# A change to a kernel

A Trainium2 kernel in Tile for eight cores. Each change is traced through the code before it is run; then its result is given, and at the end why.

## The inputs

From the reference program:

~~~python
kernel_name = 'mk_cond_seq_d2_seqx_r4_610567'
~~~

The reference program's inputs, by name, type and shape, before any split over the cores:

~~~text
x: bfloat16 [8, 256, 288]
cond_1152: bfloat16 [8, 288]
L0_cond_qkv_w: bfloat16 [288, 864]
L0_cond_qkv_b: bfloat16 [864]
L0_cond_proj_w: bfloat16 [288, 288]
L0_cond_proj_b: bfloat16 [288]
L0_cond_fc1_w: bfloat16 [288, 1152]
L0_cond_fc1_b: bfloat16 [1152]
L0_cond_fc2_w: bfloat16 [1152, 288]
L0_cond_fc2_b: bfloat16 [288]
L0_cond_ada_w: bfloat16 [288, 1728]
L0_cond_ada_b: bfloat16 [1728]
L1_cond_g1: bfloat16 [1]
L1_cond_g2: bfloat16 [1]
L1_cond_qkv_w: bfloat16 [864, 288]
L1_cond_qkv_b: bfloat16 [864]
L1_cond_qg: bfloat16 [1]
L1_cond_kg: bfloat16 [1]
L1_cond_proj_w: bfloat16 [288, 288]
L1_cond_proj_b: bfloat16 [288]
L1_cond_fc1_w: bfloat16 [1152, 288]
L1_cond_fc1_b: bfloat16 [1152]
L1_cond_fc2_w: bfloat16 [288, 1152]
L1_cond_fc2_b: bfloat16 [288]
L1_cond_ada_w: bfloat16 [1728, 288]
L1_cond_ada_b: bfloat16 [1728]
~~~

## The kernel

This version passes the check below. Parts that the changes do not touch are left out, as marked.

~~~python
import math
from contextlib import ExitStack
import concourse.tile as tile
import concourse.bass as bass
from concourse import mybir
from concourse.masks import make_identity
from concourse.replica_groups import get_cc_xor_peer_info
dt = mybir.dt
A = mybir.ActivationFunctionType
O = mybir.AluOpType
X = mybir.AxisListType.X
BF = dt.bfloat16
F32 = dt.float32
D = 288
H = 16
DH = 18
GROUPS = [list(range(8))]
def input_shard_spec():
    b = ("core_a", "core_b", "hbm")
    return {
        "x": (b, None, None),
        "L1_cond_qkv_w": (b, None),
        "L1_cond_proj_w": (b, None),
        "L1_cond_ada_w": (b, None),
        "L1_cond_ada_b": (b,),
    }
def view(base, *dims):
    return bass.AP(tensor=base.tensor, offset=base.offset, ap=[list(base.ap[0])] + [list(d) for d in dims])
def kernel(tc, ins, outs):
    nc = tc.nc
    V, S, T, G = nc.vector, nc.scalar, nc.tensor, nc.gpsimd
    def preload(name):
        return tc.keep_in_program_order(S.preload_act_table_set(name)).ins
    KC = (96, 96, 97)
    with tc.sbuf_pool(name="cst", bufs=1) as cst, \
# ... lines 36 to 38 left out
         tc.tile_pool(name="drm", bufs=1, space=bass.MemoryType.DRAM) as drm, \
         tc.psum_pool(name="pm", bufs=2) as pm, \
         tc.psum_pool(name="pv", bufs=2) as pv:
        ident = cst.tile([128, 128], BF, name="ident")
        make_identity(nc, ident[:])
        own = cst.tile([8, 9], BF, name="own")
# ... lines 45 to 47 left out
        S.preload_act_table_set("natural_log_exp_and_others")
        def rows96(t, src, lo=0, hi=None, eng=nc.sync):
            eng.dma_start(out=t[0:96, :, lo:hi], in_=src.rearrange("(c p) d -> p c d", p=96)[:, :, lo:hi])
        def row(dst, src, eng=nc.sync):
            eng.dma_start(out=dst, in_=src[:].unsqueeze(0))
        call = cst.tile([8, D], BF, name="call")
        xbf = act.tile([128, 2, D], BF, name="xbf")
        ada0 = wts.tile([97, 3, 6 * D], BF, name="ada0")
        wqkv0 = wts.tile([97, 3, 3 * D + 16], BF, name="wqkv0")
# ... lines 57 to 64 left out
        sa_ = wts.tile([108, 2, D], BF, name="sa_")
        nc.sync.dma_start(out=sa_[:], in_=ins["L1_cond_ada_w"].rearrange("(c p) d -> p c d", p=108))
        aT1 = wts.tile([97, 3, 216], BF, name="aT1")
        row(aT1[96:97, 2, :], ins["L1_cond_ada_b"])
        sq_ = wts.tile([108, D], BF, name="sq_")
        nc.sync.dma_start(out=sq_[:], in_=ins["L1_cond_qkv_w"][:, :])
        sp_ = wts.tile([36, D], BF, name="sp_")
        nc.sync.dma_start(out=sp_[:], in_=ins["L1_cond_proj_w"][:, :])
        pid = nc.sync.partition_id()
        s1_ = wts.tile([128, 2, D], BF, name="s1_")
        nc.sync.dma_start(out=s1_[:, 0, :], in_=ins["L1_cond_fc1_w"][bass.ds(pid * 128, 128), :])
        nc.sync.dma_start(out=s1_[:, 1, :], in_=ins["L1_cond_fc1_w"][1024:1152, :])
        s2_ = wts.tile([96, 3, 2, 128], BF, name="s2_")
# ... lines 78 to 80 left out
        wp0 = wts.tile([72, 4, D], BF, name="wp0")
# ... lines 82 to 84 left out
        bp0 = wts.tile([1, D], BF, name="bp0")
        row(bp0[:], ins["L0_cond_proj_b"])
        w10 = wts.tile([97, 3, 4 * D], BF, name="w10")
        rows96(w10, ins["L0_cond_fc1_w"], 0, 4 * D)
        row(w10[96:97, 2, :], ins["L0_cond_fc1_b"])
        w20 = wts.tile([128, 9, D], BF, name="w20")
        nc.sync.dma_start(out=w20[:], in_=ins["L0_cond_fc2_w"].rearrange("(c p) d -> p c d", p=128))
        b20 = wts.tile([1, D], BF, name="b20")
        row(b20[:], ins["L0_cond_fc2_b"])
        NR = 272
        wA = wts.tile([97, 8, 3, NR], BF, name="wA")
        for lo, n, nm in ((0, 108, "qkv"), (108, 128, "fc1"), (236, 36, "proj")):
            nc.sync.dma_start(out=wA[96:97, :, 2, lo:lo + n],
                              in_=ins["L1_cond_%s_b" % nm][0:8 * n].rearrange("(o r n) -> o r n", o=1, r=8))
        w18 = wts.tile([97, 3, 128], BF, name="w18")
        row(w18[96:97, 2, :], ins["L1_cond_fc1_b"][1024:1152])
        w2A = wts.tile([128, 8, D], BF, name="w2A")
        w28 = wts.tile([128, D], BF, name="w28")
        b21 = wts.tile([1, D], BF, name="b21")
        row(b21[:], ins["L1_cond_fc2_b"])
        gv = cst.tile([128, 4], BF, name="gv")
        for i, n in enumerate(("g1", "g2", "qg", "kg")):
            nc.sync.dma_start(out=gv[:, i:i + 1], in_=ins["L1_cond_" + n][:].unsqueeze(0).to_broadcast([128, 1]))
        wz = cst.tile([128, 256], BF, name="wz")
        V.memset(wz[:], 0.0)
        epst = cst.tile([128, 1], F32, name="epst")
        V.memset(epst[:], 1e-6)
        mhalf = cst.tile([128, 1], F32, name="mhalf")
        V.memset(mhalf[:], -0.5)
        ln256 = cst.tile([128, 1], F32, name="ln256")
        V.memset(ln256[:], 0.5 * math.log(65536.0))
        ones = cst.tile([96, 128], BF, name="ones")
        V.memset(ones[:], 1.0)
        ones128 = cst.tile([128, 1], BF, name="ones128")
        V.memset(ones128[:], 1.0)
        oh = cst.tile([128, H, 8], BF, name="oh")
        nb = cst.tile([128, 128], BF, name="nb")
# ... lines 122 to 125 left out
        xq = cst.tile([128, 3, 128], BF, name="xq")
# ... lines 127 to 129 left out
        perm = cst.tile([128, 4, 128], BF, name="perm")
# ... lines 131 to 135 left out
        def warm(n, p=None):
            p = pv.tile([128, 256], F32, name="pv") if p is None else p
            for _ in range(n):
                m = tc.keep_in_program_order(T.matmul(p[:], lhsT=wz[:, 0:128], rhs=wz[:], start=True, stop=True))
            return m.ins
        warm(10)
        scA = cst.tile([97, 3, 9], BF, name="scA")
        G.memset(scA[96:97], 1.0)
        with tc.high_priority():
            pt = pm.tile([96, 3, 9], F32, name="pm")
            for c in range(3):
                T.matmul(pt[:, c, :], lhsT=call[:, 96 * c:96 * c + 96], rhs=own[:], start=True, stop=True)
            warmed = warm(8)
            e = cst.tile([96, 3, 9], F32, name="e")
            V.tensor_scalar(e[:], pt[:], -80.0, None, O.max)
            S.activation(e[:], e[:], A.Exp, scale=-1.0)
            V.tensor_scalar(e[:], e[:], 1.0, None, O.add)
            V.reciprocal(e[:], e[:])
            V.tensor_tensor(scA[0:96], pt[:], e[:], O.mult)
        def ada_cols(w, mts, out):
            p = pm.tile([96, 18], F32, name="pm")
            for mt in mts:
                for c in range(3):
                    T.matmul(p[:, mt:mt + 1], lhsT=w[0:KC[c], c, mt * 96:(mt + 1) * 96], rhs=scA[0:KC[c], c, 8:9],
                             start=(c == 0), stop=(c == 2))
            V.tensor_copy(out[:, mts[0]:mts[-1] + 1], p[:, mts[0]:mts[-1] + 1])
        xr = act.tile([128, 2, D], F32, name="xr")
        G.tensor_copy(xr[:], xbf[:])
        def new_hT():
            hT = tmp.tile([97, 3, 256], BF, name="hT", bufs=4)
            G.memset(hT[96:97, 2, :], 1.0)
            return hT
        def norm_first(hT, onep, shift):
            pt = [pm.tile([96, 2, 256], BF, name="pm") for _ in range(2)]
            rs = tmp.tile([128, 2], F32, name="rs2")
            mv = tmp.tile([128, 2, 2], F32, name="mv2")
            for t in range(2):
                st = tmp.tile([128, 6], F32, name="st")
                V.bn_stats(st[:], xbf[:, t, :])
                V.bn_aggr(mv[:, t, :], st[:])
            S.activation(rs[:], mv[:, :, 1], A.Ln, bias=epst[:])
            S.activation(rs[:], rs[:], A.Exp, scale=-0.5)
            for t in range(2):
                xn = tmp.tile([128, D], BF, name="xn")
                V.tensor_scalar(xn[:], xbf[:, t, :], mv[:, t, 0:1], rs[:, t:t + 1], O.subtract, O.mult)
                for c in range(3):
                    T.transpose(pt[c % 2][:, c // 2, 128 * t:128 * t + 128], xn[:, c * 96:(c + 1) * 96], ident[:])
            for c in range(3):
                o = view(hT[0:96, c, 0:1], [128, 2], [8, 8], [64, 2], [1, 8])
                i = view(pt[c % 2][:, c // 2, 0:1], [128, 2], [16, 8], [8, 2], [1, 8])
                if c == 1:
                    S.activation(o, i, A.Identity, scale=onep[:, c:c + 1], bias=shift[:, c:c + 1])
                else:
                    V.tensor_scalar(o, i, onep[:, c:c + 1], shift[:, c:c + 1], O.mult, O.add)
        def norm_T(t, layer, hT, onep, shift, gain=None, act_rs=True, act_c=1):
            xn = tmp.tile([128, D], BF, name="xn")
            rs = tmp.tile([128, 1], F32, name="rs")
            mv = tmp.tile([128, 2], F32, name="mv")
            if layer == 0:
                st = tmp.tile([128, 6], F32, name="st")
                V.bn_stats(st[:], xr[:, t, :])
                V.bn_aggr(mv[:], st[:])
            else:
                sq = tmp.tile([128, D], F32, name="sq")
                S.activation(sq[:], xr[:, t, :], A.Square, accum_out=rs[:])
            yield
            if layer == 0:
                S.activation(rs[:], mv[:, 1:2], A.Ln, bias=epst[:])
                S.activation(rs[:], rs[:], A.Exp, scale=-0.5)
            elif act_rs:
                V.tensor_scalar(rs[:], rs[:], 1e-24, None, O.max)
                S.activation(rs[:], rs[:], A.Ln, scale=65536.0)
                S.activation(rs[:], rs[:], A.Exp, scale=-0.5, bias=ln256[:])
            else:
                G.tensor_scalar(rs[:], rs[:], 1e-24, None, O.max)
                G.tensor_tensor(rs[:], rs[:], mhalf[:], O.pow)
            yield
            if layer == 0:
                V.tensor_scalar(xn[:], xr[:, t, :], mv[:, 0:1], rs[:], O.subtract, O.mult)
            else:
                V.tensor_scalar(xn[:], xr[:, t, :], rs[:], gain, O.mult, O.mult)
            yield
            if act_c is None:
                pt = pm.tile([96, 3, 128], BF, name="pm")
                pc = [pt[:, c, :] for c in range(3)]
            else:
                pt = [pm.tile([96, 2, 128], BF, name="pm") for _ in range(2)]
                pc = [pt[c == act_c][:, c // 2, :] for c in range(3)]
            for c in range(3):
                T.transpose(pc[c], xn[:, c * 96:(c + 1) * 96], ident[:])
            yield
            for c in range(3):
                o, i = hT[0:96, c, 128 * t:128 * t + 128], pc[c]
                if c == act_c:
                    S.activation(o, i, A.Identity, scale=onep[:, c:c + 1], bias=shift[:, c:c + 1])
                else:
                    V.tensor_scalar(o, i, onep[:, c:c + 1], shift[:, c:c + 1], O.mult, O.add)
            yield
        lall = cst.tile([128, 4, 16], F32, name="lall")
        def attn0(pb, hT, wp, bp, safe=False, fill=None):
            qkv = act.tile([128, 3, 4, 4, 64], BF, name="qkv0")
            fill = fill or {}
            def then(k):
                if k in fill:
                    fill[k]()
            def proj(s, ah):
                p = (pv if s == 2 else pb).tile([128, 2, 4, 64], F32, name="pv" if s == 2 else "pb")
                for a in range(2):
                    for c in range(3):
                        for jj in range(4):
                            o = s * D + (8 * ah + 4 * a + jj) * DH
                            rhs = view(hT[0:KC[c], c, 64 * jj:64 * jj + 1], [-128 if jj & 2 else 128, 2],
                                       [-64 if jj & 1 else 64, 2], [1, 64])
                            T.matmul(p[32 * jj:32 * jj + 32, a], lhsT=wqkv0[0:KC[c], c, o:o + 32], rhs=rhs,
                                     start=(c == 0), stop=(c == 2))
                return p
            def evac(cp, p, s, ah):
                cp(qkv[:, s, :, 2 * ah:2 * ah + 2, :].rearrange("p r a c -> p a r c"), p[:])
            def shift(cp, s, lo, hi):
                p = pb.tile([128, 2, 256], F32, name="pb")
                for r in range(lo, hi):
                    T.matmul(p[:, r - lo], lhsT=xq[:, r - 1], rhs=qkv[:, s, r].rearrange("p a c -> p (a c)"),
                             start=True, stop=True)
                cp(qkv[:, s, lo:hi].rearrange("p r a c -> p r (a c)"), p[:, 0:hi - lo])
            evac(V.tensor_copy, proj(1, 0), 1, 0)
            evac(S.copy, proj(1, 1), 1, 1)
# ... lines 262 to 267 left out
            def grp(s, rows, f):
                return view(qkv[rows, s, 0, 0, f:f + 1], [8, 128])
            if safe:
                mx = tmp.tile([128, 128], BF, name="mx")
                V.memset(mx[:], 0.0)
                for f in range(8):
                    for j in range(4):
                        p = pb.tile([128, 128], F32, name="pb")
# ... lines 276 to 280 left out
                pt = pm.tile([128, 128], BF, name="pm")
                T.transpose(pt[:], mx[:], ident[:])
                nmx = tmp.tile([128, 128], BF, name="nmx")
                V.tensor_scalar(nmx[:], pt[:], -1.0, None, O.mult)
            sps, pes = {}, {}
            def mask(ih, j):
                sps[ih, j] = pb.tile([128, 4, 128], F32, name="pb")
                r = slice(32 * j, 32 * j + 8)
                T.matmul(sps[ih, j][:], lhsT=oh[r].rearrange("p a m -> p (a m)"),
                         rhs=nb[r].unsqueeze(1).to_broadcast([8, 4, 128]), start=True, stop=False)
            def score(ih, js):
                for i in range(4):
                    for j in js:
                        r = slice(32 * j, 32 * j + DH)
                        T.matmul(sps[ih, j][:, i, :], lhsT=grp(1, r, 4 * ih + i), rhs=grp(0, r, 4 * ih + i),
                                 start=False, stop=(i == 3 and not safe))
                        if safe:
                            r, g = slice(32 * j, 32 * j + 8), 32 * j + 4 * ih + i
                            T.matmul(sps[ih, j][:, i, :], lhsT=ident[r, g:g + 1].to_broadcast([8, 128]), rhs=nmx[r],
                                     start=False, stop=(i == 3))
                for j in js:
                    pe = tmp.tile([128, 4, 128], BF, name="pe", bufs=8)
                    S.activation(pe[:], sps[ih, j][:], A.Exp, scale=DH ** -0.5)
                    pes[ih, j] = pe
            ve = act.tile([128, 8, 4, DH + 1], BF, name="ve")
# ... lines 306 to 309 left out
            def v_T(ih):
                pt = pm.tile([128, 4, 4, 32], BF, name="pm")
                for i in range(4):
                    T.transpose(pt[:, i].rearrange("p j d -> p (j d)"), grp(2, slice(0, 128), 4 * ih + i), ident[:])
                for r in range(4):
                    rr = slice(32 * r, 32 * r + 32)
                    V.tensor_copy(
                        ve[rr, 4 * ih:4 * ih + 4, :, 0:DH],
                        view(pt[rr, 0, r, 0:1], [128, 4], [-64 if r & 2 else 64, 2], [-32 if r & 1 else 32, 2], [1, DH]))
            for j in range(4):
                mask(0, j)
            then("gate")
            score(0, range(4))
            evac(V.tensor_copy, proj(2, 0), 2, 0)
            evac(V.tensor_copy, proj(2, 1), 2, 1)
# ... lines 325 to 328 left out
            for j in (2, 3):
                mask(1, j)
            score(1, (2, 3))
            v_T(1)
            o = [pv.tile([128, 16, DH + 1], F32, name="pv") for _ in range(2)]
            at = tmp.tile([128, 2, 2, 8, DH], BF, name="at")
            def weigh(ih, j):
                for i in range(4):
                    T.matmul(o[j // 2][:, (j % 2) * 8 + ih * 4 + i, :], lhsT=pes[ih, j][:, i, :],
                             rhs=ve[:, 4 * ih + i, j, :], start=True, stop=True)
            then("warm1")
            for j in range(4):
                weigh(0, j)
            then("gate1")
            for j in range(4):
                weigh(1, j)
            ou = [o[u][:].rearrange("p (b f) d -> p b f d", b=2) for u in range(2)]
            rc = [tmp.tile([128, 2, 8, 1], F32, name="rc") for _ in range(2)]
            for u in range(2):
                V.reciprocal(rc[u][:], ou[u][:, :, :, DH:DH + 1])
            for u in range(2):
                V.tensor_tensor(at[:, :, u], ou[u][:, :, :, 0:DH], rc[u][:].to_broadcast([128, 2, 8, DH]), O.mult)
            for u in range(2):
                V.tensor_copy(lall[:, u].rearrange("p (b f o) -> p b f o", b=2, o=1), ou[u][:, :, :, DH:DH + 1])
            then("cols")
            aT = tmp.tile([72, 4, 256], BF, name="aT0")
            pt = [pm.tile([72, 4, 128], BF, name="pm") for _ in range(2)]
            for u in range(2):
# ... lines 357 to 360 left out
            for b in range(2):
                (V.tensor_copy if b else S.copy)(aT[:, :, 128 * b:128 * b + 128], pt[b][:])
            then("share")
            def out(t):
                p = pv.tile([128, D], F32, name="pv")
                T.matmul(p[:], lhsT=ones[0:1, :], rhs=bp[:], start=True, stop=False)
                for c in range(4):
                    T.matmul(p[:], lhsT=aT[:, c, t * 128:(t + 1) * 128], rhs=wp[:, c, :], start=False, stop=(c == 3))
                V.tensor_tensor(xr[:, t, :], xr[:, t, :], p[:], O.add)
            return out
        qn = act.tile([128, 2, 32, 32], BF, name="qn")
        V.memset(qn[:], 0.0)
        v = act.tile([128, 2, H, DH + 1], BF, name="v1")
        V.memset(v[:, :, :, DH:DH + 1], 1.0)
        def attn1(pb, hT, wp, safe=False, fill=None):
            fill = fill or {}
            def then(k):
                if k in fill:
                    fill[k]()
            qk = act.tile([128, 4, 2, 256], BF, name="qk")
            rn = tmp.tile([128, 2, 32], F32, name="rn")
            p, sq = {}, {}
            def project(t):
                p[t] = [pb.tile([128, 432], F32, name="pb") for _ in range(2)]
                for i in range(2):
                    for c in range(3):
                        T.matmul(p[t][i][:], lhsT=hT[0:KC[c], c, t * 128:(t + 1) * 128],
                                 rhs=wA[0:KC[c], 4 * i:4 * i + 4, c, 0:108], start=(c == 0), stop=(c == 2))
            def squares(t, i):
                if i == 0:
                    sq[t] = tmp.tile([128, 576], F32, name="sqk")
                    S.activation(sq[t][:, 0:432], p[t][0][:], A.Square)
                else:
                    S.activation(sq[t][:, 432:576], p[t][1][:, 0:144], A.Square)
            def values(t):
                S.copy(v[:, t, :, 0:DH], p[t][1][:, 144:432].rearrange("p (h d) -> p h d", h=H))
            def sums(t):
                s3 = sq[t][:].rearrange("p (h d) -> p h d", d=DH)
                V.tensor_reduce(rn[:, t, 0:24], s3[:, 0:24], axis=X, op=O.add)
                V.tensor_reduce(rn[:, t, 24:32], s3[:, 24:32], axis=X, op=O.add)
                V.tensor_scalar(rn[:, t], rn[:, t], 1e-24, None, O.max)
            def lengths(t):
                S.activation(rn[:, t], rn[:, t], A.Ln, scale=65536.0)
                S.activation(rn[:, t], rn[:, t], A.Exp, scale=-0.5, bias=ln256[:])
            def scale(t):
                for i, lo, n in ((0, 0, 16), (0, 16, 8), (1, 24, 8)):
                    x = p[t][i][:, (lo % 24) * DH:(lo % 24 + n) * DH].rearrange("p (h d) -> p h d", d=DH)
                    r = rn[:, t, lo:lo + n].unsqueeze(2).to_broadcast([128, n, DH])
                    if lo == 0:
                        V.scalar_tensor_tensor(qn[:, t, 0:n, 0:DH], x, gs[:, 2:3], r, O.mult, O.mult)
                    else:
                        V.tensor_tensor(qn[:, t, lo:lo + n, 0:DH], x, r, O.mult)
            def qk_T(t, gs_, cp):
                pt = pm.tile([128, len(gs_), 2, 128], BF, name="pm")
                for k, g in enumerate(gs_):
                    for s in range(2):
                        T.transpose(pt[:, k, s], qn[:, t, 16 * s + 4 * g:16 * s + 4 * g + 4, :].rearrange("p h d -> p (h d)"),
                                    ident[:])
                cp(qk[:, gs_[0]:gs_[-1] + 1, :, 128 * t:128 * t + 128], pt[:])
            at = tmp.tile([128, 2, H, DH], BF, name="at")
            aT = tmp.tile([97, 3, 256], BF, name="aT")
            G.memset(aT[96:97, 2, :], 1.0)
            sps = {}
            def score(hp):
                g, j0 = hp // 2, 2 * (hp % 2)
                sp = sps[hp] = ps.tile([128, 2, 2, 256], F32, name="ps")
                for kt in range(2):
                    for j in (j0, j0 + 1):
                        r = slice(32 * j, 32 * j + DH)
                        T.matmul(sp[:, j - j0, kt, :], lhsT=qk[r, g, 1, kt * 128:(kt + 1) * 128], rhs=qk[r, g, 0, :],
                                 start=True, stop=not safe)
                        if safe:
                            rm = slice(32 * j, 32 * j + 4)
                            T.matmul(sp[:, j - j0, kt, :], lhsT=ident[rm, 32 * j + g:32 * j + g + 1].to_broadcast([4, 128]),
                                     rhs=nmx[rm].rearrange("p t q -> p (t q)"), start=False, stop=True)
            project(0)
            yield
            squares(0, 0)
            squares(0, 1)
            yield
            sums(0)
            project(1)
            squares(1, 0)
            lengths(0)
            squares(1, 1)
            sums(1)
            scale(0)
            lengths(1)
            values(0)
            values(1)
            then("wait0")
            qk_T(0, (0, 1), S.copy)
            qk_T(0, (2, 3), S.copy)
            scale(1)
            then("wait1")
            yield
            for g in range(4):
                qk_T(1, (g,), V.tensor_copy)
                if g == 0 and not safe:
                    heads = ExitStack()
                    ps = heads.enter_context(tc.psum_pool(name="ps", bufs=2, reuse_waits="tile"))
                    score(0)
                    score(1)
            then("wait2")
            if safe:
                mx = tmp.tile([128, 2, 128], BF, name="mx1")
                V.memset(mx[:], 0.0)
                for h in range(H):
                    r = slice(32 * (h % 4), 32 * (h % 4) + DH)
                    for t in range(2):
                        pp = pv.tile([128, 256], F32, name="pv")
                        T.matmul(pp[:], lhsT=qk[r, h // 4, 0, t * 128:(t + 1) * 128], rhs=qk[r, h // 4, 1, :],
                                 start=True, stop=True)
                        V.tensor_reduce(mx[:, t, 32 * (h % 4) + h // 4:32 * (h % 4) + h // 4 + 1], pp[:], axis=X, op=O.max)
                pt = pm.tile([128, 2, 128], BF, name="pm")
                for t in range(2):
                    T.transpose(pt[:, t], mx[:, t], ident[:])
                nmx = tmp.tile([128, 2, 128], BF, name="nmx1")
# ... lines 479 to 484 left out
            def at_T(c):
                pt = pm.tile([96, 256], BF, name="pm")
                for t in range(2):
                    T.transpose(pt[:, 128 * t:128 * t + 128], at[:, t].rearrange("p h d -> p (h d)")[:, c * 96:(c + 1) * 96], ident[:])
                V.tensor_copy(aT[0:96, c, :], pt[:])
            for hp in range(8):
                if 2 * hp in (0, 8, 14):
                    lo, n = 2 * hp, {0: 8, 8: 6, 14: 2}[2 * hp]
                    o = pv.tile([128, 2, n, DH + 1], F32, name="pv")
                pe = tmp.tile([128, 2, 2, 256], BF, name="pe1")
# ... lines 495 to 504 left out
                if hp in (3, 6, 7):
                    rc = tmp.tile([128, 2, n, 1], F32, name="rc%d" % n)
# ... lines 507 to 515 left out
            for t in range(2):
                pp = pv.tile([128, D], F32, name="pv")
# ... lines 518 to 520 left out
                V.tensor_tensor(xr[:, t, :], xr[:, t, :], pp[:], O.add)
            yield
        def mlp(pb, t, hT, w1, w2, b2, func, out):
            m = tmp.tile([128, 9, 128], BF, name="m")
            for q in range(3):
                n = 4 if q < 2 else 1
                p = pb.tile([128, 4, 128], F32, name="pb")
                for i in range(n):
                    for c in range(3):
                        T.matmul(p[:, i, :], lhsT=w1(4 * q + i, c), rhs=hT[0:KC[c], c, t * 128:(t + 1) * 128],
                                 start=(c == 0), stop=(c == 2))
                S.activation(m[:, 4 * q:4 * q + n, :], p[:, 0:n, :], func)
                yield
            po = pv.tile([128, D], F32, name="pv")
            T.matmul(po[:], lhsT=ones[0:1, :], rhs=b2[:], start=True, stop=False)
            for q in range(3):
                for c in range(4 * q, min(4 * q + 4, 9)):
                    T.matmul(po[:], lhsT=m[:, c, :], rhs=w2(c), start=False, stop=(c == 8))
                yield
            V.tensor_tensor(out[:, t, :], xr[:, t, :], po[:], O.add)
            yield
        acol0 = act.tile([96, 18], F32, name="acol0")
        onep0 = act.tile([96, 6], F32, name="onep0")
        with tc.high_priority():
            with tc.issue_after(warmed):
                ada_cols(ada0, range(0, 6), acol0)
            V.tensor_scalar(onep0[:, 0:3], acol0[:, 3:6], 1.0, None, O.add)
        hT = new_hT()
        with tc.issue_after(own_.ins):
            norm_first(hT, onep0[:, 0:3], acol0[:, 0:3])
        g0 = [act.tile([128, D], BF, name="g0_%d" % i) for i in range(2)]
        wp0g = wts.tile([72, 4, D], BF, name="wp0g")
        bp0g = wts.tile([1, D], BF, name="bp0g")
        w20g = wts.tile([128, 9, D], BF, name="w20g")
        b20g = wts.tile([1, D], BF, name="b20g")
        def gate0(p, i):
            for c in range(3):
                T.matmul(p[:], lhsT=scA[0:KC[c], c, 8:9].to_broadcast([KC[c], 128]),
                         rhs=ada0[0:KC[c], c, (9 * i + 6) * 96:(9 * i + 6) * 96 + D], start=(c == 0), stop=(c == 2))
            (S.copy if i else V.tensor_copy)(g0[i][:], p[:])
        def fold0a():
            gate0(pm.tile([128, D], F32, name="pm"), 0)
            G.tensor_tensor(wp0g[:], wp0[:], g0[0][0:72].unsqueeze(1).to_broadcast([72, 4, D]), O.mult)
            G.tensor_tensor(bp0g[:], bp0[:], g0[0][0:1], O.mult)
        def fold0b(pb):
            gate0(pb.tile([128, D], F32, name="pb"), 1)
            G.tensor_tensor(w20g[:], w20[:], g0[1][:].unsqueeze(1).to_broadcast([128, 9, D]), O.mult)
            G.tensor_tensor(b20g[:], b20[:], g0[1][0:1], O.mult)
        def cols0(pb):
            p = pb.tile([96, 18], F32, name="pb")
            for mt in range(9, 15):
                for c in range(3):
                    T.matmul(p[:, mt:mt + 1], lhsT=ada0[0:KC[c], c, mt * 96:(mt + 1) * 96], rhs=scA[0:KC[c], c, 8:9],
                             start=(c == 0), stop=(c == 2))
            yield
            V.tensor_copy(acol0[:, 9:15], p[:, 9:15])
            V.tensor_scalar(onep0[:, 3:6], acol0[:, 12:15], 1.0, None, O.add)
            yield
        myA = wts.tile([96, 3, NR], BF, name="myA")
        my2 = wts.tile([128, D], BF, name="my2")
        a1 = act.tile([8, 216], F32, name="a1")
        a1d = drm.tile([8, 216], F32, name="a1d")
        acol1 = act.tile([96, 18], F32, name="acol1")
        onep1 = act.tile([96, 6], F32, name="onep1")
        gs = cst.tile([128, 3], F32, name="gs")
        def share1(pb):
            G.tensor_scalar(gs[:, 0:2], gv[:, 0:2], math.sqrt(D), None, O.mult)
            G.tensor_tensor(gs[:, 2:3], gv[:, 2:3], gv[:, 3:4], O.mult)
            G.tensor_scalar(gs[:, 2:3], gs[:, 2:3], math.sqrt(DH), None, O.mult)
            for c in range(3):
                pt = pb.tile([96, 2, 108], BF, name="pb")
                for i in range(2):
                    T.transpose(pt[:, i, :], sa_[:, i, 96 * c:96 * c + 96], ident[0:108, 0:108])
                S.copy(aT1[0:96, c, :], pt[:].rearrange("p i n -> p (i n)"))
        def share1a(pb):
            p = pb.tile([8, 216], F32, name="pb")
            for c in range(3):
                T.matmul(p[:], lhsT=scA[0:KC[c], c, 0:8], rhs=aT1[0:KC[c], c, :], start=(c == 0), stop=(c == 2))
            S.copy(a1[:], p[:])
        def share1b(pb, c):
            pt = pb.tile([96, NR], BF, name="pb")
            f = slice(96 * c, 96 * c + 96)
            T.transpose(pt[:, 0:108], sq_[:, f], ident[0:108, 0:108])
            T.transpose(pt[:, 108:236], s1_[:, 0, f], ident[:])
            T.transpose(pt[:, 236:272], sp_[:, f], ident[0:36, 0:36])
            yield
            S.copy(myA[:, c, :], pt[:])
            yield
        def share1c():
            pt = pm.tile([128, 2, D], BF, name="pm")
            for i in range(2):
                for c in range(3):
                    T.transpose(pt[:, i, 96 * c:96 * c + 96], s2_[:, c, i, :], ident[0:96, 0:96])
            V.tensor_copy(my2[:], pt[:, 0, :])
            V.tensor_copy(w28[:], pt[:, 1, :])
        def share1d():
            pt = pm.tile([96, 3, 128], BF, name="pm")
            for c in range(3):
                T.transpose(pt[:, c, :], s1_[:, 1, 96 * c:96 * c + 96], ident[:])
            V.tensor_copy(w18[0:96], pt[:])
        def exchange(out, mine, **pattern):
            with tc.collective(replica_groups=GROUPS, shared_outs=[out], sems=1) as cc:
                (recv,) = cc.sems
                cc.wait_inc(recv, cc.remote_dma_broadcast_einops(out, mine, remote_sem=recv, **pattern), acquire=[out])
        wp1g = wts.tile([97, 8, 3, 36], BF, name="wp1g")
        w21g = wts.tile([128, 9, D], BF, name="w21g")
        b21g = wts.tile([1, D], BF, name="b21g")
        g1t = [act.tile([128, D], BF, name="g1_%d" % i) for i in range(2)]
        def fold1():
            nc.sync.dma_start(out=acol1[:], in_=a1d[:].rearrange("r f -> (r f)").rearrange("(v p) -> p v", p=96))
            V.tensor_scalar(onep1[:].rearrange("p (i v) -> p i v", i=2),
                            acol1[:].rearrange("p (i v) -> p i v", i=2)[:, :, 3:6], 1.0, None, O.add)
        thb = act.tile([96, 2, 3], BF, name="thb")
        def tanh1():
            S.activation(thb[:], acol1[:].rearrange("p (i v) -> p i v", i=2)[:, :, 6:9], A.Tanh)
        def gate1(i):
            p = pm.tile([128, D], F32, name="pm")
            for c in range(3):
                T.matmul(p[:, 96 * c:96 * c + 96], lhsT=thb[:, i, c:c + 1].to_broadcast([96, 128]), rhs=ident[0:96, 0:96],
                         start=True, stop=True)
            V.tensor_copy(g1t[i][:], p[:])
        def fold1b():
            gr = g1t[0][:].rearrange("p (r n) -> p r n", r=8)
            G.tensor_tensor(wp1g[0:96], wA[0:96, :, :, 236:272], gr[0:96].unsqueeze(2).to_broadcast([96, 8, 3, 36]), O.mult)
            G.tensor_tensor(wp1g[96:97, :, 2], wA[96:97, :, 2, 236:272], gr[96:97], O.mult)
            G.tensor_tensor(w21g[:, 0:8], w2A[:], g1t[1][:].unsqueeze(1).to_broadcast([128, 8, D]), O.mult)
            G.tensor_tensor(w21g[:, 8], w28[:], g1t[1][:], O.mult)
            G.tensor_tensor(b21g[:], b21[:], g1t[1][0:1], O.mult)
        xo = act.tile([128, 2, D], BF, name="xo")
        def mlp0(pb, t, hT):
            return mlp(pb, t, hT, lambda i, c: w10[0:KC[c], c, 128 * i:128 * i + 128], lambda c: w20g[:, c, :], b20g, A.Gelu, xr)
        def mlp1(pb, t, hT):
            return mlp(pb, t, hT, lambda i, c: (wA[0:KC[c], i, c, 108:236] if i < 8 else w18[0:KC[c], c, :]),
                lambda c: w21g[:, c, :], b21g, A.Gelu_apprx_tanh, xo)
        def norm0b(t, hT):
            return norm_T(t, 0, hT, onep0[:, 3:6], acol0[:, 9:12], act_c=None)
        def norm1(t, hT, i, act_rs=True, act_c=1):
            return norm_T(t, 1, hT, onep1[:, 3 * i:3 * i + 3], acol1[:, 9 * i:9 * i + 3], gs[:, i:i + 1], act_rs, act_c)
        def step(*gens, n=1):
            for _ in range(n):
                for g in gens:
                    next(g)
        PE, ACT, DVE = mybir.EngineType.PE, mybir.EngineType.Activation, mybir.EngineType.DVE
        okl = act.tile([128, 64], F32, name="okl")
        okb = act.tile([128, 64], BF, name="okb")
        okn = act.tile([1, 1], F32, name="okn")
        oka = act.tile([1, 8, 1], F32, name="oka")
        oki = act.tile([1, 1], dt.int32, name="oki")
        def count():
            lf = lall[:].rearrange("p t h -> p (t h)")
            G.tensor_scalar(okl[:], lf, 1e-30, None, O.is_ge)
            G.tensor_scalar(okb[:], lf, 1e36, None, O.is_le)
            G.tensor_tensor(okb[:], okb[:], okl[:], O.mult)
            p = pm.tile([1, 64], F32, name="pm")
            T.matmul(p[:], lhsT=ones128[:], rhs=okb[:], start=True, stop=True)
            V.tensor_reduce(okn[:], p[:], axis=X, op=O.add)
            exchange(oka[:], okn[:], repeat="R p f -> S p R f")
        every = [act.tile([128, 8, D], BF, name="every%d" % t) for t in range(2)]
        for t in range(2):
            G.memset(every[t][:], 0.0)
        def warm_pm(n):
            return lambda: warm(n, pm.tile([128, 256], F32, name="pm"))
        h0, h1, h2 = new_hT(), new_hT(), new_hT()
        first = ExitStack()
        first.enter_context(tc.manual_schedule(engines={PE, ACT, DVE}))
        banks = ExitStack()
        pb = banks.enter_context(tc.psum_pool(name="pb", bufs=4))
        cols = cols0(pb)
        out = attn0(pb, hT, wp0g, bp0g, False, {
            "warm1": lambda: warm(3), "gate": fold0a, "gate1": lambda: fold0b(pb),
            "cols": lambda: step(cols, n=2), "share": lambda: (share1(pb), warm(3))})
        out(0)
        n0, n1 = norm0b(0, h0), norm0b(1, h0)
        step(n0, n=2)
        out(1)
        share1a(pb)
        exchange(a1d[:], a1[:], rearrange="R S f -> S R f")
        warm(3)
        step(share1b(pb, 0), n=2)
        warm(2)
        step(n0, n1, n0, n1)
        preload("gelu_and_others")
        b1, b2 = share1b(pb, 1), share1b(pb, 2)
        step(b1)
        warm(2)
        step(n0, n1)
        step(b2)
        m0, m1 = mlp0(pb, 0, h0), mlp0(pb, 1, h0)
        step(m0)
        step(n1)
        step(m0)
        step(n1)
        step(m0)
        step(b1, b2)
        fold1()
        exchange(wA[0:96].rearrange("p r c n -> p r (c n)"), myA[:].rearrange("p c n -> p (c n)"), repeat="R p f -> S p R f")
        step(m0, n=4)
        n0, n1 = norm1(0, h1, 0, False), norm1(1, h1, 0)
        step(m1)
        step(n0, n=2)
        step(m1, n=2)
        tanh1()
        preload("natural_log_exp_and_others")
        step(n0)
        step(m1, n=3)
        step(n0)
        step(m1)
        warm(6)
        step(n0)
        a1_ = attn1(pb, h1, wp1g, False, {
            "wait0": lambda: warm(6), "wait1": lambda: warm(12), "wait2": lambda: warm(3),
            "head0": lambda: (share1c(), exchange(w2A[:], my2[:], repeat="R p f -> S p R f")),
            "head1": lambda: (gate1(0), warm_pm(2)()), "head2": lambda: (gate1(1), warm_pm(2)()),
            "head3": lambda: (share1d(), fold1b(), warm_pm(2)()), **{"head%d" % i: warm_pm(3) for i in range(4, 7)}})
        step(n1)
        step(a1_)
        step(n1, n=2)
        step(a1_)
        step(n1, n=2)
        step(a1_)
        banks.close()
        step(a1_)
        banks = ExitStack()
        pb = banks.enter_context(tc.psum_pool(name="pb", bufs=4))
        n0, n1 = norm1(0, h2, 1, act_c=None), norm1(1, h2, 1, act_c=None)
        warm(14)
        step(n0, n=2)
        step(n1)
        step(n0)
        step(n1)
        preload("gelu_apprx_tanh_and_others")
        step(n0)
        warm(4)
        step(n0)
        step(n1)
        m0, m1 = mlp1(pb, 0, h2), mlp1(pb, 1, h2)
        step(m0)
        step(n1, n=2)
        step(m0)
        count()
# ... lines 761 to 763 left out
        step(m0, n=2)
        step(m1, n=2)
        step(m0)
        step(m1, n=4)
        V.tensor_reduce(oki[:], oka[:, :, 0], axis=X, op=O.min)
        banks.close()
        first.close()
        ov = outs[0].rearrange("r (p u) d -> u p r d", u=2)
        def store(t):
            (nc.scalar if t else nc.sync).dma_start(out=ov[t][:, 1:8], in_=every[t][:, 1:8])
        def gather():
            for t in range(2):
                (nc.scalar if t else nc.sync).dma_start(out=ov[t][:, 0], in_=xo[:, t, :])
            with tc.collective(replica_groups=GROUPS, shared_outs=[every[0][:], every[1][:]], sems=2) as cc:
                for arm in tc.SwitchCoreId([mybir.EngineType.Pool], n=128):
# ... lines 779 to 784 left out
                    else:
                        cc.wait_entry_barrier(synchronizes=[every[0][:], every[1][:]])
                        n = sum(get_cc_xor_peer_info(arm.logical + k, k, node_id_4=arm.node_id_4).peer_dma_mask.bit_count()
                                for k in range(1, 8))
                        for t in range(2):
                            cc.wait_inc(cc.sems[t], n, acquire=[every[t][:]])
            for t in range(2):
                store(t)
        def gather_again():
            with tc.collective(replica_groups=GROUPS, shared_outs=[every[0][:], every[1][:]], sems=1) as cc:
                (recv,) = cc.sems
                n = sum(cc.remote_dma_broadcast_einops(every[t][:], xo[:, t, :], remote_sem=recv, repeat="R p f -> S p R f")
                        for t in range(2))
                cc.wait_inc(recv, n, acquire=[every[0][:], every[1][:]])
            for t in range(2):
                (nc.scalar if t else nc.sync).dma_start(out=ov[t][:, 0], in_=xo[:, t, :])
                store(t)
# ... lines 802 to 823 left out
~~~

## The check

Each version is built for the chip and then run in the instruction-level simulator with its race detector on. The run must end, and the outputs must be finite and agree with the reference within bounds. A version can fail by a data race, a semaphore race, a deadlock, NaN or inf, wrong values, a read of memory that it has not written, or a refusal by the build. The simulator fills memory that was never written with NaN and refuses most reads of bytes that still belong to an earlier tile. Tile gives a tile its slot at its first write; tiles of one tag take their slots in the order in which the code first writes them, while other ready work may be reordered; a deadlock over slots is found when the kernel is built.

## Change 1, to the kernel above

~~~diff
--- before.py
+++ after.py
@@ -187,7 +187,7 @@
                     S.activation(o, i, A.Identity, scale=onep[:, c:c + 1], bias=shift[:, c:c + 1])
                 else:
                     V.tensor_scalar(o, i, onep[:, c:c + 1], shift[:, c:c + 1], O.mult, O.add)
-        def norm_T(t, layer, hT, onep, shift, gain=None, act_rs=True, act_c=1):
+        def norm_T(t, layer, hT, onep, shift, gain=None, act_rs=True, act_c=(1,)):
             xn = tmp.tile([128, D], BF, name="xn")
             rs = tmp.tile([128, 1], F32, name="rs")
             mv = tmp.tile([128, 2], F32, name="mv")
@@ -215,18 +215,19 @@
             else:
                 V.tensor_scalar(xn[:], xr[:, t, :], rs[:], gain, O.mult, O.mult)
             yield
-            if act_c is None:
+            if not act_c:
                 pt = pm.tile([96, 3, 128], BF, name="pm")
                 pc = [pt[:, c, :] for c in range(3)]
             else:
                 pt = [pm.tile([96, 2, 128], BF, name="pm") for _ in range(2)]
-                pc = [pt[c == act_c][:, c // 2, :] for c in range(3)]
+                own_c = [[c for c in range(3) if c not in act_c], act_c]
+                pc = [pt[c in act_c][:, own_c[c in act_c].index(c), :] for c in range(3)]
             for c in range(3):
                 T.transpose(pc[c], xn[:, c * 96:(c + 1) * 96], ident[:])
             yield
             for c in range(3):
                 o, i = hT[0:96, c, 128 * t:128 * t + 128], pc[c]
-                if c == act_c:
+                if c in act_c:
                     S.activation(o, i, A.Identity, scale=onep[:, c:c + 1], bias=shift[:, c:c + 1])
                 else:
                     V.tensor_scalar(o, i, onep[:, c:c + 1], shift[:, c:c + 1], O.mult, O.add)
@@ -317,8 +318,9 @@
                         ve[rr, 4 * ih:4 * ih + 4, :, 0:DH],
                         view(pt[rr, 0, r, 0:1], [128, 4], [-64 if r & 2 else 64, 2], [-32 if r & 1 else 32, 2], [1, DH]))
             for j in range(4):
+                if j == 3:
+                    then("gate")
                 mask(0, j)
-            then("gate")
             score(0, range(4))
             evac(V.tensor_copy, proj(2, 0), 2, 0)
             evac(V.tensor_copy, proj(2, 1), 2, 1)
@@ -329,6 +331,7 @@
             for j in (2, 3):
                 mask(1, j)
             score(1, (2, 3))
+            then("cols")
             v_T(1)
             o = [pv.tile([128, 16, DH + 1], F32, name="pv") for _ in range(2)]
             at = tmp.tile([128, 2, 2, 8, DH], BF, name="at")
@@ -342,6 +345,7 @@
             then("gate1")
             for j in range(4):
                 weigh(1, j)
+            then("warm2")
             ou = [o[u][:].rearrange("p (b f) d -> p b f d", b=2) for u in range(2)]
             rc = [tmp.tile([128, 2, 8, 1], F32, name="rc") for _ in range(2)]
             for u in range(2):
@@ -350,7 +354,7 @@
                 V.tensor_tensor(at[:, :, u], ou[u][:, :, :, 0:DH], rc[u][:].to_broadcast([128, 2, 8, DH]), O.mult)
             for u in range(2):
                 V.tensor_copy(lall[:, u].rearrange("p (b f o) -> p b f o", b=2, o=1), ou[u][:, :, :, DH:DH + 1])
-            then("cols")
+            then("cols_evac")
             aT = tmp.tile([72, 4, 256], BF, name="aT0")
             pt = [pm.tile([72, 4, 128], BF, name="pm") for _ in range(2)]
             for u in range(2):
@@ -437,14 +441,14 @@
             yield
             squares(0, 0)
             squares(0, 1)
-            yield
             sums(0)
+            yield
             project(1)
+            lengths(0)
             squares(1, 0)
-            lengths(0)
             squares(1, 1)
+            scale(0)
             sums(1)
-            scale(0)
             lengths(1)
             values(0)
             values(1)
@@ -545,7 +549,8 @@
             with tc.issue_after(warmed):
                 ada_cols(ada0, range(0, 6), acol0)
             V.tensor_scalar(onep0[:, 0:3], acol0[:, 3:6], 1.0, None, O.add)
-        hT = new_hT()
+        with tc.high_priority():
+            hT = new_hT()
         with tc.issue_after(own_.ins):
             norm_first(hT, onep0[:, 0:3], acol0[:, 0:3])
         g0 = [act.tile([128, D], BF, name="g0_%d" % i) for i in range(2)]
@@ -566,14 +571,14 @@
             gate0(pb.tile([128, D], F32, name="pb"), 1)
             G.tensor_tensor(w20g[:], w20[:], g0[1][:].unsqueeze(1).to_broadcast([128, 9, D]), O.mult)
             G.tensor_tensor(b20g[:], b20[:], g0[1][0:1], O.mult)
-        def cols0(pb):
-            p = pb.tile([96, 18], F32, name="pb")
+        def cols0():
+            p = pm.tile([96, 18], F32, name="pm")
             for mt in range(9, 15):
                 for c in range(3):
                     T.matmul(p[:, mt:mt + 1], lhsT=ada0[0:KC[c], c, mt * 96:(mt + 1) * 96], rhs=scA[0:KC[c], c, 8:9],
                              start=(c == 0), stop=(c == 2))
-            yield
             V.tensor_copy(acol0[:, 9:15], p[:, 9:15])
+            yield
             V.tensor_scalar(onep0[:, 3:6], acol0[:, 12:15], 1.0, None, O.add)
             yield
         myA = wts.tile([96, 3, NR], BF, name="myA")
@@ -618,10 +623,11 @@
             for c in range(3):
                 T.transpose(pt[:, c, :], s1_[:, 1, 96 * c:96 * c + 96], ident[:])
             V.tensor_copy(w18[0:96], pt[:])
-        def exchange(out, mine, **pattern):
+        def exchange(out, mine, pieces=None, **pattern):
             with tc.collective(replica_groups=GROUPS, shared_outs=[out], sems=1) as cc:
                 (recv,) = cc.sems
-                cc.wait_inc(recv, cc.remote_dma_broadcast_einops(out, mine, remote_sem=recv, **pattern), acquire=[out])
+                n = sum(cc.remote_dma_broadcast_einops(o, i, remote_sem=recv, **pattern) for o, i in pieces or [(out, mine)])
+                cc.wait_inc(recv, n, acquire=[out])
         wp1g = wts.tile([97, 8, 3, 36], BF, name="wp1g")
         w21g = wts.tile([128, 9, D], BF, name="w21g")
         b21g = wts.tile([1, D], BF, name="b21g")
@@ -634,11 +640,13 @@
         def tanh1():
             S.activation(thb[:], acol1[:].rearrange("p (i v) -> p i v", i=2)[:, :, 6:9], A.Tanh)
         def gate1(i):
-            p = pm.tile([128, D], F32, name="pm")
+            p = pv.tile([128, D], F32, name="pv")
             for c in range(3):
                 T.matmul(p[:, 96 * c:96 * c + 96], lhsT=thb[:, i, c:c + 1].to_broadcast([96, 128]), rhs=ident[0:96, 0:96],
                          start=True, stop=True)
+            yield
             V.tensor_copy(g1t[i][:], p[:])
+            yield
         def fold1b():
             gr = g1t[0][:].rearrange("p (r n) -> p r n", r=8)
             G.tensor_tensor(wp1g[0:96], wA[0:96, :, :, 236:272], gr[0:96].unsqueeze(2).to_broadcast([96, 8, 3, 36]), O.mult)
@@ -653,8 +661,8 @@
             return mlp(pb, t, hT, lambda i, c: (wA[0:KC[c], i, c, 108:236] if i < 8 else w18[0:KC[c], c, :]),
                 lambda c: w21g[:, c, :], b21g, A.Gelu_apprx_tanh, xo)
         def norm0b(t, hT):
-            return norm_T(t, 0, hT, onep0[:, 3:6], acol0[:, 9:12], act_c=None)
-        def norm1(t, hT, i, act_rs=True, act_c=1):
+            return norm_T(t, 0, hT, onep0[:, 3:6], acol0[:, 9:12], act_c=())
+        def norm1(t, hT, i, act_rs=True, act_c=(1,)):
             return norm_T(t, 1, hT, onep1[:, 3 * i:3 * i + 3], acol1[:, 9 * i:9 * i + 3], gs[:, i:i + 1], act_rs, act_c)
         def step(*gens, n=1):
             for _ in range(n):
@@ -676,8 +684,13 @@
             V.tensor_reduce(okn[:], p[:], axis=X, op=O.add)
             exchange(oka[:], okn[:], repeat="R p f -> S p R f")
         every = [act.tile([128, 8, D], BF, name="every%d" % t) for t in range(2)]
-        for t in range(2):
-            G.memset(every[t][:], 0.0)
+        wide = cst.tile([128, 512], BF, name="wide")
+        for t in (wide, *every):
+            G.memset(t[:], 0.0)
+        def warm_wide(n=512):
+            p = pm.tile([128, 512], F32, name="pm")
+            for lo in range(0, n, 512):
+                T.matmul(p[:, 0:min(512, n - lo)], lhsT=wide[:, 0:128], rhs=wide[:, 0:min(512, n - lo)], start=True, stop=True)
         def warm_pm(n):
             return lambda: warm(n, pm.tile([128, 256], F32, name="pm"))
         h0, h1, h2 = new_hT(), new_hT(), new_hT()
@@ -685,10 +698,10 @@
         first.enter_context(tc.manual_schedule(engines={PE, ACT, DVE}))
         banks = ExitStack()
         pb = banks.enter_context(tc.psum_pool(name="pb", bufs=4))
-        cols = cols0(pb)
+        cols = cols0()
         out = attn0(pb, hT, wp0g, bp0g, False, {
-            "warm1": lambda: warm(3), "gate": fold0a, "gate1": lambda: fold0b(pb),
-            "cols": lambda: step(cols, n=2), "share": lambda: (share1(pb), warm(3))})
+            "warm1": lambda: warm(4), "gate": fold0a, "gate1": lambda: fold0b(pb), "warm2": warm_pm(5),
+            "cols": lambda: step(cols), "cols_evac": lambda: step(cols), "share": lambda: (share1(pb), warm(3))})
         out(0)
         n0, n1 = norm0b(0, h0), norm0b(1, h0)
         step(n0, n=2)
@@ -707,15 +720,15 @@
         step(b2)
         m0, m1 = mlp0(pb, 0, h0), mlp0(pb, 1, h0)
         step(m0)
+        step(b1, b2)
         step(n1)
         step(m0)
         step(n1)
         step(m0)
-        step(b1, b2)
         fold1()
-        exchange(wA[0:96].rearrange("p r c n -> p r (c n)"), myA[:].rearrange("p c n -> p (c n)"), repeat="R p f -> S p R f")
+        exchange(wA[0:96], None, [(wA[0:96, :, c, :], myA[:, c, :]) for c in range(3)], repeat="R p f -> S p R f")
         step(m0, n=4)
-        n0, n1 = norm1(0, h1, 0, False), norm1(1, h1, 0)
+        n0, n1 = norm1(0, h1, 0, False), norm1(1, h1, 0, act_c=(0, 1))
         step(m1)
         step(n0, n=2)
         step(m1, n=2)
@@ -727,11 +740,11 @@
         step(m1)
         warm(6)
         step(n0)
+        gates = [gate1(i) for i in range(2)]
         a1_ = attn1(pb, h1, wp1g, False, {
-            "wait0": lambda: warm(6), "wait1": lambda: warm(12), "wait2": lambda: warm(3),
-            "head0": lambda: (share1c(), exchange(w2A[:], my2[:], repeat="R p f -> S p R f")),
-            "head1": lambda: (gate1(0), warm_pm(2)()), "head2": lambda: (gate1(1), warm_pm(2)()),
-            "head3": lambda: (share1d(), fold1b(), warm_pm(2)()), **{"head%d" % i: warm_pm(3) for i in range(4, 7)}})
+            "wait0": lambda: warm(6), "wait1": lambda: (warm(10), step(*gates)), "wait2": lambda: (step(*gates), warm_wide(1024)),
+            "head0": lambda: (share1c(), exchange(w2A[:], my2[:], repeat="R p f -> S p R f"), warm_wide()),
+            "head1": lambda: (share1d(), fold1b(), warm_wide()), **{"head%d" % i: lambda: warm_wide(768) for i in range(2, 7)}})
         step(n1)
         step(a1_)
         step(n1, n=2)
@@ -742,7 +755,7 @@
         step(a1_)
         banks = ExitStack()
         pb = banks.enter_context(tc.psum_pool(name="pb", bufs=4))
-        n0, n1 = norm1(0, h2, 1, act_c=None), norm1(1, h2, 1, act_c=None)
+        n0, n1 = norm1(0, h2, 1, act_c=()), norm1(1, h2, 1, act_c=())
         warm(14)
         step(n0, n=2)
         step(n1)
~~~

### Trace

1. Hunks in order.
 - `norm_T`: `act_c` becomes a tuple; two `pm` tiles are indexed through `own_c`; ACT or DVE evacuates.
 - `attn0`: "gate" fires before `mask(0, 3)`; "cols" fires before `v_T(1)`; new "warm2" and "cols_evac".
 - `attn1`: `sums(0)` precedes a yield; `lengths(0)` precedes `squares(1, 0)`; `scale(0)` precedes `sums(1)`.
 - First `new_hT()` at high priority.
 - `cols0`: tag `pb` becomes `pm`; the copy precedes the first yield.
 - `exchange`: a list of pieces, one semaphore, a summed count.
 - `gate1`: a generator on `pv`.
 - `norm0b`, `norm1`: tuple arguments.
 - `wide` [128, 512] BF and `warm_wide` on `pm`.
 - Call sites: `step(b1, b2)` earlier, wA sent in three pieces, second norm1 with `(0, 1)`, gates in wait1/wait2, `share1d` and `fold1b` at head1.

2. `own_c` by hand. For `(1,)`: `own_c = [[0, 2], (1,)]`, so c=0 is `pt[0][:,0]`, c=1 is `pt[1][:,0]`, c=2 is `pt[0][:,1]`, the old layout. For `(0, 1)`: `[[2], (0, 1)]`, giving `pt[1][:,0]`, `pt[1][:,1]`, `pt[0][:,0]`. No transposes overlap, and only written slices are read. `()` takes the single-tile branch. In each split case one bank is read by ACT alone and the other by DVE alone. With `(0, 1)` `pt[1]` is written before `pt[0]`; a slot comes at the first write, so the creation order does not bind, and two slots hold both.

3. Can n1's two `pm` tiles block? `step(n1, n=2)` emits transposes and evacuation with nothing between; n0's pair was evacuated by the `step(n0)` after `warm(6)`. Both slots get free through readers already emitted on ACT and DVE.

4. "gate" before `mask(0, 3)`. `fold0a` takes one `pm` tile, three matmuls, `V.tensor_copy` to `g0[0]`, then Pool products. It needs `ada0`, `scA` and no score tile. Masks 0 to 2 have open groups in their own `pb` banks; the gate's start flag clears bits only in its own `pm` bank. The Trainium skill (PSUM page) limits a first matmul's clearing to the bank it writes, so the partial masks survive until `score` adds to them.

5. "cols". First `next`: 18 matmuls into `p[:, 9:15]`, then `V.tensor_copy(acol0[:, 9:15], p[:, 9:15])`. Second `next` at "cols_evac": `onep0[:, 3:6]` from `acol0[:, 12:15]`, just written. Two steps, two yields, so no StopIteration. The reader of `n0`'s evacuation comes later. The `pm` tile is read in the same step, so `v_T(1)` finds a slot. The columns written are exactly those read, so unwritten columns 0:9 do not matter. Lines 325 to 328 are left out; they are untouched.

6. "warm2" is `warm_pm(5)`, which itself returns a lambda, so `fill[k]()` runs `warm`. Its tile has no reader and falls free after its matmuls; the two [72,4,128] tiles follow. `warm(4)` in "warm1" writes one `pv` tile before `weigh` first writes `o[0]`; one more matmul changes no slot.

7. `attn1` order, t=0 first. ACT: squares(0,0), squares(0,1), n1's Identities for c=0,1, lengths(0), squares(1,0), squares(1,1), lengths(1), values. DVE: sums(0), n1's c=2, scale(0), sums(1). `sums(0)` waits for squares(0), emitted earlier; `lengths(0)` waits for `sums(0)`; `scale(0)` waits for `lengths(0)`; `sums(1)` waits for squares(1). Every edge points backward in emission, so these in-order queues have no cycle. `rn[:, 0]` and `rn[:, 1]` are disjoint. `sq[1]` follows sums(0) in text, so even one slot would do.

8. Do `scale(0)` (DVE) and `values(0)` (ACT) collide on `p[0][1]`? Both read one bank; Tile serializes two engines on the same bank of a tensor, as it must for `squares` and `scale`. The dependency runs scale then values, in emission order. `pb`: four 1728-byte tiles, four slots, after m1's seven steps have ended its use.

9. High-priority `new_hT()`: a Pool memset of row 96, chunk 2. `hT`, `h0`, `h1`, `h2` make four tiles of `bufs=4`, so none of these four reuses a slot.

10. `exchange`. With `pieces=None` the list is `[(out, mine)]`, the old call. For wA, c=0..2: output [96, 8, 272], input [96, 272], matching `"R p f -> S p R f"` as [p, R, f] and [p, f]; the pieces tile the old 816 columns. Semaphore: could the wait be met by a subset? The wait is on n, the sum of all three returned counts, so no proper subset of increments reaches it; `gather_again` sums integer counts on one semaphore likewise. `acquire=[out]` covers all of wA[0:96], so projections and `fold1b` follow it. Bias DMAs write partition 96 only, outside the output.

11. Is `myA` written first? `share1b` c=0 finished early; `step(b1, b2)` now runs after m0's first step, copying c=1 and c=2 before the exchange. Their `pb` tiles leave sooner: m0's first tile plus these two is three of four.

12. Gates on `pv`. At wait0 warm takes one slot, at wait1 warm takes the other, then gate 0 and gate 1 take both as those are released by PE. Does anything on `pv` get written before wait2? Between lie `qk_T` on `pm` and `score` on `ps`: none. `step(*gates)` at wait2 copies both to `g1t`, and `o` is first written later. If a `pv` writer lay between, PE would stall; the printed loop has none. `thb` was written by `tanh1` before. `banks.close()` frees `pb`, which the gates do not use.

13. `fold1b` at head1 reads `g1t[0]`, `g1t[1]` (wait2), `w2A` (exchange emitted at head0), `w28` (share1c at head0), wA. All writers precede it. Does Pool waiting for `w2A` lock the cores? Each core's send of `my2` is emitted at head0, ahead of this product, and for its data depends on `share1c` only, so every peer's data likely goes out first. The output projection's `wp1g` comes before `w21g` in the text. The unprinted lines 495 to 515 are not judged.

14. `warm_wide`: 512 fp32 is 2048 bytes, one bank. n=768 gives widths 512, 256; n=1024 gives 512, 512; moving size stays at 512. `wide` is memset by Pool before its first use. It adds 1 KiB per partition, and the total cannot be formed. Loop variable `t` now ends as a tile, yet printed functions take `t` as a parameter or rebind it.

15. Forecast. No fault followed from the printed lines. The riskiest new access is the remote writing of wA in three pieces, closed by `cc.wait_inc(recv, n, acquire=[out])` with n the full sum; the second is the pair of gate tiles filling `pv`, closed by `step(*gates)` at wait2 before any other `pv` write. The remaining doubt lies in the left-out head loop and the broadcast helper's acceptance of the strided pieces. A pass is expected.

Verdict before the run: it passes the check (chance of passing: 83 in 100).

### Result

The version passed the check.

## Why change 1 passed

A near version read memory that it had not written, or went out of bounds:

~~~text
concourse.bass_interp.WorkerFailure: Worker process crashed during simulation: 1 (exit code 1), 2 (exit code 1), 3 (exit code 1), 4 (exit code 1), 5 (exit code 1), 6 (exit code 1), 7 (exit code 1), 8 (exit code 1)
Worker 1 raised RuntimeError: Attempt to read data for sbuf tensor w2A_173 (id: 25) accessed memory that's uninitialized
(The other workers' errors are in this exception's `raised`, and on stderr.)
~~~

From that version to this one (the hunks that bear on the fault; 6 others are left out):

~~~diff
--- before.py
+++ after.py
@@ -742,7 +743,7 @@
         gates = [gate1(i) for i in range(2)]
         a1_ = attn1(pb, h1, wp1g, False, {
-            "wait0": lambda: warm(6), "wait1": lambda: (warm(10), step(*gates)), "wait2": lambda: (step(*gates), fold1b()),
-            "head0": lambda: (share1c(), exchange(w2A[:], my2[:], repeat="R p f -> S p R f")),
-            "head1": lambda: share1d(), **{"head%d" % i: lambda: warm_wide(768) for i in range(2, 7)}})
+            "wait0": lambda: warm(6), "wait1": lambda: (warm(10), step(*gates)), "wait2": lambda: (step(*gates), warm_wide(1024)),
+            "head0": lambda: (share1c(), exchange(w2A[:], my2[:], repeat="R p f -> S p R f"), warm_wide()),
+            "head1": lambda: (share1d(), fold1b(), warm_wide()), **{"head%d" % i: lambda: warm_wide(768) for i in range(2, 7)}})
         step(n1)
         step(a1_)
~~~

The change could most easily break at the new place of `fold1b`, which reads `w2A` in `G.tensor_tensor(w21g[:, 0:8], w2A[:], ...)`.

The only printed writer of `w2A` is `exchange(w2A[:], my2[:], ...)` under "head0". `cc.wait_inc` executes nothing itself. It makes this core's later accesses to the `acquire=[out]` buffer wait for the count, so a read written earlier has neither data nor a wait. This version calls `fold1b()` under "head1", after "head0" has emitted `share1c()` and the exchange. The earlier kernel had it under "head3", also after.

The near version had `"wait2": lambda: (step(*gates), fold1b())`. "wait2" runs before the head loop, so the product read `w2A` before anything had written it. That matches its message: "sbuf tensor w2A_173 ... accessed memory that's uninitialized". `w28`, written by `share1c`, would have been read too early as well (not run to that point). The message does not name the reader; `fold1b` is the only printed early one.

The deciding rule comes from the code's emission order, the settled behaviour of `wait_inc`, and the message.

On a chip. No chip run of this version is shown, and a pass in the simulator leaves that open.

The trace in hindsight. Step 13 decided it: it listed `g1t`, `w2A`, `w28` and `wA` and put each writer before "head1". Step 15 instead ranked the three wA pieces as the riskiest access.

Recounted: 18 matmuls in `cols0`, 3 × 272 = 816, 432 × 4 = 1728 bytes, seven steps of `m1`, widths 512 and 256. Each piece gives 8 × 2 = 16 increments, 48 in all, so step 10's full sum holds.

Step 13's "depends on `share1c` only" rests on a guess about the collective, whose own conditions are not printed, and leaves lines 495 to 515 unjudged. The pass settles, for the simulator, the doubts about the helper taking strided pieces and about the left-out head loop.

To carry over. When a fold that consumes an exchanged buffer is moved between hooks, check that the exchange writing that buffer, and its `acquire=`, is emitted at an earlier hook, since only later reads wait for the count.
